# Macaron block with ternary gated feed-forward and grouped-query causal attention

A Trainium2 kernel in raw Bass, and a series of changes to it. Each change is traced through the code, then its result is given.

The kernel runs a feed-forward phase, causal attention and a second feed-forward phase over eight chunks of 512 rows, with `x` held on chip throughout. PE does the projections, scores and transposes into eight PSUM banks, which the phases reuse under different names (`U`, `GT`, `SM`, `ST`, `PV`, `MI`). The scalar engine does activations and copies, the vector engine does row maxima, residuals and normalisation, Pool does causal masks, low parts and output additions, and SP moves data by DMA. Attention takes four sequences per pair and four head groups per sequence, so group n = 4 * b + g runs from 0 to 63. Each engine has its own program, and counting semaphores are the only order between them.

## The inputs

The reference program's inputs, by name, type and shape:

~~~text
L0_attn_x: float32 [16, 256, 256]
L0_attn_Wq: float32 [16, 256, 16]
L0_attn_bq: float32 [16, 16]
L0_attn_Wk: float32 [4, 256, 16]
L0_attn_bk: float32 [4, 16]
L0_attn_Wv: float32 [4, 256, 16]
L0_attn_bv: float32 [4, 16]
L0_ffn_W_up: float32 [1024, 256]
L0_ffn_W_gate: float32 [1024, 256]
L0_ffn_W_down: float32 [256, 1024]
~~~

## The kernel

This version passes the check below. Parts that the changes do not touch are left out, as marked.

~~~python
from contextlib import ExitStack
import concourse.bass as bass
from concourse import mybir
P = 128
ALU = mybir.AluOpType
ACT = mybir.ActivationFunctionType
AXX = mybir.AxisListType.X
F32 = mybir.dt.float32
F16 = mybir.dt.float16
U32 = mybir.dt.uint32
I32 = mybir.dt.int32
RMAX = bass.bass_isa.ReduceOp.max
LN_EPS = 1e-5
QUANT_EPS = 1e-8
MASKED = -1e30
QK_BOUND = 2048.0
MAX_UNIT = 4096.0
MAX_UNIT_TWICE = 0x6C006C00
EXPONENT_BITS = 0x7F800000
RSQRT_GUESS = 0x5F3759DF
RSTD_STEPS = 12
BATCHES = [[(0, 0), (0, 1)], [(0, 2)], [(0, 3), (0, 4)], [(0, 5), (0, 6)], [(1, 0), (1, 1)], [(0, 7), (1, 2)],
           [(1, 3), (1, 4)], [(1, 5), (1, 6)], [(1, 7), (2, 0)], [(2, 1), (2, 2)], [(2, 3), (2, 4)], [(2, 5), (2, 6)],
           [(2, 7)]]
def macaron_block(nc, heads, x_in, w_qkv, b_qkv, w_up_t, w_gate_t, w_down_t, out):
    NB, S, D = x_in.shape
    H, G, DH = heads
    HPG = H // G
    F = w_up_t.shape[1]
    ND = D // P
    NE = F // P
    TC = 512
    TT = TC // P
    NC = NB * S // TC
    BC = TC // S
    QT = S // P
    NT = NC * TT
    HH = H // 2
    VW = 32
# ... lines 40 to 42 left out
    q_scr = nc.dram_tensor("q_scratch", (2, 2, DH, H // 2, 2, TC), F16)
    k_scr = nc.dram_tensor("k_scratch", (2, 2, 2, DH, G, TC), F16)
    with ExitStack() as ctx:
        def sb(name, shape, dt=F32):
            return ctx.enter_context(nc.sbuf_tensor(name, shape, dt))
        def sem(name):
            return ctx.enter_context(nc.semaphore(name))
# ... lines 50 to 72 left out
        NB_LN = len(BATCHES)
# ... lines 74 to 101 left out
        bank = [ctx.enter_context(nc.psum_tensor(f"bank{i}", [P, 512], F32)) for i in range(8)]
        U, GT, ACC, TR = bank[0:2], bank[2:4], bank[4:6], bank[6:8]
        SM, ST, PV, MI = bank[0:3], bank[3:5], bank[5], bank[6:8]
        MT = PV[:, S:2 * S]
        FIRST_MT = ST[0][:, 0:S]
# ... lines 107 to 110 left out
        pool_self = sem("pool_self")
        abs_ready = sem("abs_ready")
        wsum_ready = sem("wsum_ready")
        dve_self = sem("dve_self")
        tern_ready = sem("tern_ready")
        thr_ready = sem("thr_ready")
        most_ready = sem("most_ready")
        bound_ready = sem("bound_ready")
        attn_w_ready = sem("attn_w_ready")
        ln_stats, ln_mv, ln_rstd = sem("ln_stats"), sem("ln_mv"), sem("ln_rstd")
        xn_ready = sem("xn_ready")
        shift_ready = sem("shift_ready")
        tr_ready = sem("tr_ready")
        xnh_ready, xnl_ready = sem("xnh_ready"), sem("xnl_ready")
        xh_ready, xl_ready = sem("xh_ready"), sem("xl_ready")
        u_ready, g_ready = sem("u_ready"), sem("g_ready")
        silu_ready, hid_ready = sem("silu_ready"), sem("hid_ready")
        hh_ready, hl_ready = sem("hh_ready"), sem("hl_ready")
        acc_ready, res_done = sem("acc_ready"), sem("res_done")
        xT_ready = sem("xT_ready")
        qkv_ready = sem("qkv_ready")
        qkv_hi, qkv_lo = sem("qkv_hi"), sem("qkv_lo")
        vT_ready, vtr_ready, val_ready = sem("vT_ready"), sem("vtr_ready"), sem("val_ready")
        scr_written = sem("scr_written")
        st_loaded = [[sem(f"st_loaded{n}{seq}") for seq in range(2)] for n in range(2)]
# ... lines 136 to 138 left out
        st_ready, exp_done, prob_ready = sem("st_ready"), sem("exp_done"), sem("prob_ready")
        pv_ready, oT_ready = sem("pv_ready"), sem("oT_ready")
        otr_ready, rec_ready, onorm_ready = sem("otr_ready"), sem("rec_ready"), sem("onorm_ready")
        xadd_done = sem("xadd_done")
        out_done = sem("out_done")
        dve_passed, pe_passed = sem("dve_passed"), sem("pe_passed")
        pool_passed, sp_passed = sem("pool_passed"), sem("sp_passed")
        N_SCR, N_ST = 4, 4
        def batch_of(q):
            place = (q // NC, q % NC)
            n = [place in batch for batch in BATCHES].index(True)
            return n, TT * BATCHES[n].index(place)
        NG = NB * G
        def half_of(w, half):
            return w.rearrange("p (t n) -> p t n", n=F)[:, :, half * F // 2:(half + 1) * F // 2]
        block = ctx.enter_context(nc.Block())
        @block.sync
        def _(sp):
            def load_weights(m, w):
                for half in range(2):
                    sp.dma_start(w_raw[:, m, half * F:(half + 1) * F].rearrange("p (t n) -> p t n", n=w.shape[1]),
                                 w.rearrange("(a t p) n -> a p t n", a=2, p=P)[half]).then_inc(ld_w[m][half], 16)
            sp.dma_start(x[:, 0:TT, :], x_dram[:, 0:TT, :]).then_inc(ld_x0, 16)
            sp.dma_start(x[:, TT:2 * TT, :], x_dram[:, TT:2 * TT, :]).then_inc(ld_x1, 16)
            load_weights(0, w_up_t)
            load_weights(1, w_gate_t)
            load_weights(2, w_down_t)
            sp.dma_start(wqkv[:, :, :], w_qkv.rearrange("(t p) n -> p t n", p=P)).then_inc(ld_attn, 16)
            sp.dma_start(b_col[:, :], b_qkv).then_inc(ld_attn, 16)
            sp.dma_start(x[:, 2 * TT:NT, :], x_dram[:, 2 * TT:NT, :]).then_inc(ld_xr, 16)
            def x_parts(n, par):
                if not isinstance(n, int) or n > 1:
                    sp.wait_ge(g_ready, NE * (n - 1))
                    sp.sem_inc(sp_passed)
# ... lines 173 to 177 left out
            def write_keys(c, par):
                sp.wait_ge(qkv_lo, 3 * c + 1)
                for twice in range(2):
                    sp.dma_start(k_scr[par, :, twice].rearrange("a d g t -> (d g) a t"),
                                 k_hl[G * DH:P, :, :]).then_inc(scr_written, 16)
            def write_queries(c, par, m):
                sp.wait_ge(qkv_lo, 3 * c + m + 2)
                sp.dma_start(q_scr[par, :, :, :, m].rearrange("a d h t -> (d h) a t"),
                             q_hl[:, :, m, :]).then_inc(scr_written, 16)
# ... lines 187 to 195 left out
            def load_max(b, k, half):
                par, seq = k // 2 % 2, k % 2
                sp.wait_ge(mxlo_ready, 2 * b + half + 1)
                heads, cols = slice(half * HH, (half + 1) * HH), slice(seq * S, (seq + 1) * S)
                for part in range(2):
                    sp.dma_start(q_st[64 + part:65 + part, par, heads, cols],
                                 mx_hl[:, half, part, :]).then_inc(mx_loaded[half], 16)
# ... lines 203 to 243 left out
            x_parts(NC + 1, 1)
            def store(t0, n):
                sp.wait_ge(res_done, 2 + NT + t0 + n)
                sp.dma_start(out_dram[:, bass.ds(t0, n), :], x[:, bass.ds(t0, n), :]).then_inc(out_done, 16)
            for i in range(NC // 2 - 1):
                for par in range(2):
# ... lines 250 to 256 left out
        def _(pool):
            steps = [0]
            def step(ins):
                steps[0] += 1
                ins.then_inc(pool_self, 1)
                pool.wait_ge(pool_self, steps[0])
            step(pool.memset(ident32[:, :], 0.0))
            step(pool.affine_select(out=ident32[:, :], in_=ident32[:, :], compare_op=ALU.not_equal, fill=1.0,
                                    base=0, pattern=[[-1, P]], channel_multiplier=1))
            pool.memset(ones[:, :], 1.0).then_inc(const_ready, 1)
            pool.wait_ge(const_ready, 1)
            step(pool.memset(k_st[64:P, :, :, :].bitcast(U32), 0))
# ... lines 269 to 272 left out
            def causal(n, par):
                pool.wait_ge(exp_done, 3 * n + 3)
                pool.sem_inc(pool_passed)
                early = prob[:, par, 0:2, :].rearrange("p i (h q) -> p (i h) q", q=S)[:, :, 0:P]
                late = prob[:, par, 2, :].rearrange("p (h q) -> p h q", q=P)
                pool.affine_select(out=early, in_=early, compare_op=ALU.is_ge, fill=0.0, base=0,
                                   pattern=[[0, HPG], [1, P]], channel_multiplier=-1)
                pool.affine_select(out=late, in_=late, compare_op=ALU.is_ge, fill=0.0, base=0,
                                   pattern=[[0, HPG], [1, P]], channel_multiplier=-1).then_inc(prob_ready, 1)
            def max_rest(b, half):
                pool.wait_ge(mx_ready, 2 * b + half + 1)
                if not isinstance(b, int) or b > 0:
                    pool.wait_ge(mx_loaded[half], 32 * b)
                pool.tensor_tensor(mx_hl[:, half, 1, :], mx_32[:, half, :], mx_hl[:, half, 0, :],
                                   ALU.subtract).then_inc(mxlo_ready, 1)
            def attention_pair(pair, last):
                c0 = 2 * pair
                for k in range(4):
                    b, odd = 2 * c0 + k, k % 2
                    c = c0 + k // 2
                    for g in range(G):
                        end = last and k == 3
                        if odd and g in (2, 3):
                            add_output(b - 1, g - 2, 3 - g)
                        if not (end and g == 3):
                            causal(4 * b + g + 1, (g + 1) % 2)
                        if g in (0, 2) and not end:
                            max_rest(b + 1, g // 2)
                    if last and k == 3:
                        normed_parts(NC + 1, 2 * NC + 1, xnl_ready, NC)
                    if odd:
                        add_output(b, 0, 0)
                        add_output(b, 1, 1)
            def add_output(b, n, qt):
                pool.wait_ge(onorm_ready, 2 * b + n + 3)
                tile = x[:, 2 * b + qt, :]
                pool.tensor_tensor(tile, tile, o_norm[:, qt, :], ALU.add).then_inc(xadd_done, 1)
            def normed_chunk(q, last_read, count):
                n, at = batch_of(q)
                pool.wait_ge(ln_rstd, RSTD_STEPS * (n + 1))
                pool.wait_ge(last_read, count)
                for t in range(TT):
                    ins = pool.tensor_scalar(xn[:, t, :], x[:, TT * (q % NC) + t, :], mv[:, n, at + t, 0:1],
                                             rstd[:, n, at + t:at + t + 1], ALU.subtract, ALU.mult)
                ins.then_inc(xn_ready, 1)
            def low_part(n, q):
                pool.wait_ge(xnh_ready, n)
                pool.wait_ge(xn_ready, q + 1)
                pool.wait_ge(xl_ready, 16 * n)
                pool.tensor_tensor(xnl[:, :, :], xn[:, :, :], xnh[:, :, :], ALU.subtract).then_inc(xnl_ready, 1)
            def normed_parts(n, q, last_read, count):
                normed_chunk(q, last_read, count)
                pool.wait_ge(xn_ready, q + 1)
                pool.wait_ge(xh_ready, 16 * n)
                pool.tensor_copy(xnh[:, :, :], xn[:, :, :]).then_inc(xnh_ready, 1)
                low_part(n, q)
            low_part(1, 1)
            step(pool.memset(val[:, :, :, :, :], 0.0))
            pool.memset(val[:, :, :, :, DH:DH + 1], 1.0).then_inc(const_ready, 1)
            pool.wait_ge(const_ready, 2)
            pool.memset(o_norm[:, :, :], 0.0).then_inc(xadd_done, 2)
            pool.wait_ge(xadd_done, 2)
            low_part(2, 2)
            pool.wait_ge(xnl_ready, 2)
            pool.memset(q_st[64:P, :, :, :].bitcast(U32), 0).then_inc(const_ready, 1)
            pool.wait_ge(const_ready, 3)
            for c in range(3, NC - 1):
                low_part(c, c)
            pool.wait_ge(most_ready, 1)
            pool.partition_all_reduce(qk_bound[:, :], qk_most[:, :], P, RMAX).then_inc(bound_ready, 1)
            low_part(NC - 1, NC - 1)
            normed_chunk(NC, xnl_ready, NC - 1)
            normed_chunk(NC + 1, tr_ready, 4)
            max_rest(0, 0)
            max_rest(0, 1)
            causal(0, 0)
            for i in range(NC // 2 - 1):
                attention_pair(i, False)
            attention_pair(NC // 2 - 1, True)
            for c in range(2, NC):
                low_part(NC + c, 2 * NC + c)
        @block.scalar
        def _(act):
            def abs_sum(m, half):
                act.wait_ge(ld_w[m][half], 16)
                if m or half:
                    act.wait_ge(abs_ready, 2 * m + half)
                act.activation(w_abs[:, 0:F], w_raw[:, m, half * F:(half + 1) * F], ACT.Abs,
                               accum_out=w_sum[:, m, half:half + 1]).then_inc(abs_ready, 1)
            def first_x_high(d):
                act.wait_ge(tr_ready, d + 1)
                act.activation(xh[:, 0, :, d, :], TR[d][:, :].rearrange("p (t q) -> p t q", t=TT),
                               ACT.Copy).then_inc(xh_ready, 16 // ND)
            def feed_forward(ph):
                def chunk(c, par, beside=None):
# ... lines 368 to 380 left out
                def first_chunk(e):
                    if e < 2:
                        abs_sum(2, e)
                    if e in (2, 3):
# ... lines 385 to 388 left out
                        if e == 3:
                            ins.then_inc(xn_ready, 1)
                def next_normed(c, begin):
                    n, (k, at) = NC * ph + c, batch_of(2 * NC * ph + c)
                    def part(e):
                        if e == begin:
                            act.wait_ge(shift_ready, k + 1)
                            act.wait_ge(xh_ready, 16 * n)
                            for t in range(TT):
                                ins = act.activation(xnh[:, t, :], x[:, TT * c + t, :], ACT.Identity,
                                                     scale=rstd[:, k, at + t:at + t + 1], bias=shift[:, k, at + t:at + t + 1])
                            ins.then_inc(xnh_ready, 1)
                        if e == begin + 1:
                            if n > 1:
                                act.wait_ge(xnl_ready, n - 1)
                            for t in range(TT):
                                ins = act.activation(xn[:, t, :], x[:, TT * c + t, :], ACT.Identity,
                                                     scale=rstd[:, k, at + t:at + t + 1], bias=shift[:, k, at + t:at + t + 1])
                            ins.then_inc(xn_ready, 1)
                    return part
                def hidden_high(s, par, e):
                    act.wait_ge(hid_ready, s + 1)
                    act.activation(hh[:, par, e, :], hid[:, e % 4, :], ACT.Copy).then_inc(hh_ready, 1)
                def attention_start(e):
                    if e == 0:
# ... lines 414 to 427 left out
            def xT_copy(c, tiles=range(ND)):
                for d in tiles:
                    act.wait_ge(tr_ready, 2 * (c + 1) + d + 1)
                    act.activation(xT[:, d, :], MI[d][:, :], ACT.Copy).then_inc(xT_ready, 1)
            def key_high(c):
                act.wait_ge(qkv_ready, 3 * c + 1)
                if isinstance(c, int) and c == 0:
                    act.wait_ge(attn_w_ready, 3)
                else:
                    act.wait_ge(scr_written, 16 * N_SCR * c)
                act.activation(k_hl[G * DH:P, 0, :], MI[0][G * DH:P, :], ACT.Identity,
                               bias=b_col[G * DH:P, 0:1]).then_inc(qkv_hi, 1)
            def values(c):
                act.wait_ge(qkv_ready, 3 * c + 1)
                act.activation(vT[:, :], MI[0][0:G * DH, :], ACT.Identity, bias=b_col[0:G * DH, 0:1]).then_inc(vT_ready, 1)
            def query_high(c, m):
                act.wait_ge(qkv_ready, 3 * c + m + 2)
                act.activation(q_hl[:, 0, m, :], MI[1 - m][:, :], ACT.Identity,
                               bias=b_col[:, m + 1:m + 2]).then_inc(qkv_hi, 1)
            def val_copy(c, par):
                act.wait_ge(vtr_ready, c + 1)
                act.activation(val[:, par, :, :, 0:DH],
                               MI[1][:, 0:TT * G * DH].rearrange("p (t g d) -> p t g d", t=TT, g=G),
                               ACT.Copy).then_inc(val_ready, 1)
            def max_copy(b, half):
                act.wait_ge(mxT_ready, 2 * b + half + 1)
                if not (isinstance(b, int) and b == 0):
                    act.wait_ge(mx_loaded[half], 32 * b)
                maxima = FIRST_MT if isinstance(b, int) and b + half == 0 else MT
                act.activation(mx_hl[:, half, 0, :], maxima[0:HH, :], ACT.Copy, scale=-1.0 / MAX_UNIT)
                act.activation(mx_32[:, half, :], maxima[0:HH, :], ACT.Copy,
                               scale=-1.0 / MAX_UNIT).then_inc(mx_ready, 1)
            def exps(n, place, parts):
                for i in parts:
                    act.wait_ge(st_ready, 3 * n + i + 1)
                    act.activation(prob[:, place % 2, i, :], ST[(3 * place + i) % 2][:, :], ACT.Exp,
                                   scale=qk_scale[:, 4:5]).then_inc(exp_done, 1)
            def attention_pair(pair, last):
                c0 = 2 * pair
                for k in range(4):
                    b, odd = 2 * c0 + k, k % 2
                    c, par = c0 + k // 2, k // 2
                    for g in range(G):
                        n, end = 4 * b + g, last and k == 3
                        ahead = (n + 1, 4 * k + g + 1)
                        if not (end and g == 3):
                            exps(*ahead, range(0, 1))
                        if not last:
                            if not odd and g == 2:
                                key_high(c + 2)
                            if not odd and g == 3:
                                query_high(c + 2, 0)
                            if odd and g == 1:
                                query_high(c + 2, 1)
                        if not (end and g == 3):
                            exps(*ahead, range(1, 3))
                        if not odd and g == 0 and not last:
                            xT_copy(c + 2, range(0, 1))
                        if end and g == 3:
                            act.activation(silu[:, 1, 0:1], silu[:, 1, 0:1], ACT.Silu)
                        act.wait_ge(pv_ready, n + 1)
                        if g in (0, 2) and not end:
                            max_copy(b + 1, g // 2)
                        act.activation(oT[:, odd, g, :], PV[:, 0:S], ACT.Copy).then_inc(oT_ready, 1)
                        if odd and g == 3 and not last:
                            val_copy(c + 2, par)
                        if not odd and g == 0 and not last:
                            xT_copy(c + 2, range(1, 2))
                        if not odd and g == 2 and not last:
                            values(c + 2)
                        if not last and (odd, g) in NORM_PLACES:
                            normed_tile(NC + c + 3, 2 * c + 8, NORM_PLACES.index((odd, g)))
            NORM_PLACES = [(0, 1), (0, 3), (1, 1), (1, 3)]
            def normed_tile(q, count, t):
                k, at = batch_of(q)
                if t == 0:
                    act.wait_ge(shift_ready, k + 1)
                    act.wait_ge(tr_ready, count)
                ins = act.activation(xn[:, t, :], x[:, TT * (q % NC) + t, :], ACT.Identity,
                                     scale=rstd[:, k, at + t:at + t + 1], bias=shift[:, k, at + t:at + t + 1])
                if t == TT - 1:
                    ins.then_inc(xn_ready, 1)
            def attention():
                xT_copy(1)
                act.activation(silu[:, 0, 0:1], silu[:, 0, 0:1], ACT.Exp)
                for t in range(TT):
                    normed_tile(NC + 2, 6, t)
                key_high(1)
                values(1)
                query_high(1, 0)
                max_copy(0, 0)
                query_high(1, 1)
                max_copy(0, 1)
                val_copy(1, 1)
                act.sem_inc(oT_ready)
                exps(0, 0, range(3))
                for i in range(NC // 2 - 1):
                    attention_pair(i, False)
                attention_pair(NC // 2 - 1, True)
            act.wait_ge(const_ready, 1)
            act.activation(silu[:, 1, 0:1], ones[:, 0:1], ACT.Silu)
            for m in range(2):
                for half in range(2):
# ... lines 531 to 537 left out
        def _(dve):
            steps = [0]
            def step(ins):
                steps[0] += 1
                ins.then_inc(dve_self, 1)
                dve.wait_ge(dve_self, steps[0])
# ... lines 544 to 550 left out
            def ternary(m, half):
                cols = slice(half * F // 2, (half + 1) * F // 2)
                raw, neg = half_of(w_raw[:, m, :], half), w_neg[2 * half + m]
                step(dve.tensor_scalar(neg, raw, w_thr[:, m, 1:2], None, ALU.is_lt))
                dve.scalar_tensor_tensor(out=(wT_up, wT_gate)[m][:, :, cols], in0=raw, scalar=w_thr[:, m, 0:1],
                                         in1=neg, op0=ALU.is_gt, op1=ALU.subtract).then_inc(tern_ready, 1)
            def ternary_down(half):
                raw, neg = w_raw[:, 2, half * F:(half + 1) * F], w_neg[2 + half].rearrange("p e n -> p (e n)")
                dve.wait_ge(tern_ready, 4)
                step(dve.tensor_scalar(neg, raw, w_thr[:, 2, 1:2], None, ALU.is_lt))
                dve.scalar_tensor_tensor(out=wT_down[:, half * 4:half * 4 + 4, :].rearrange("p e n -> p (e n)"), in0=raw,
                                         scalar=w_thr[:, 2, 0:1], in1=neg, op0=ALU.is_gt,
                                         op1=ALU.subtract).then_inc(tern_ready, 1)
            counted = {"stats": 0, "moments": 0}
            def ln_stats_of(q, tiles):
# ... lines 566 to 604 left out
            def ln_shift(n):
                w = TT * len(BATCHES[n])
                dve.wait_ge(ln_rstd, RSTD_STEPS * (n + 1))
                dve.scalar_tensor_tensor(out=shift[:, n, 0:w], in0=mv[:, n, 0:w, 0], scalar=-1.0, in1=rstd[:, n, 0:w],
                                         op0=ALU.mult, op1=ALU.mult).then_inc(shift_ready, 1)
            def ln_first():
                dve.wait_ge(ld_x0, 16)
# ... lines 612 to 618 left out
                for t in range(TT):
                    ins = dve.tensor_scalar(xn[:, t, :], x[:, t, :], mv[:, 0, t, 0:1], rstd[:, 0, t:t + 1],
                                            ALU.subtract, ALU.mult)
                ins.then_inc(xn_ready, 1)
            def first_x_low(d):
                dve.wait_ge(xh_ready, 16 // ND * (d + 1))
                dve.tensor_tensor(xl[:, 0, :, d, :], TR[d][:, :].rearrange("p (t q) -> p t q", t=TT), xh[:, 0, :, d, :],
                                  ALU.subtract).then_inc(xl_ready, 16 // ND)
            def feed_forward(ph):
                def norm_beside(c, e):
# ... lines 629 to 639 left out
                    def rstd_in(n, first_e):
                        if first_e <= e < first_e + 2:
                            ln_rstd_steps(n, range(6 * (e - first_e), 6 * (e - first_e) + 6))
# ... lines 643 to 666 left out
                def chunk(c, par, down, beside=None):
                    first = c == 0
                    for e in range(NE):
# ... lines 670 to 674 left out
                        dve.scalar_tensor_tensor(out=hid[:, e % 4, :], in0=silu[:, e % 2, :], scalar=h_unit[:, 0:1],
                                                 in1=GT[e % 2][:, :], op0=ALU.mult, op1=ALU.mult).then_inc(hid_ready, 1)
                        if e:
                            hidden_low(s - 1, par, e - 1)
# ... lines 679 to 685 left out
                def hidden_low(s, par, e):
                    dve.wait_ge(hh_ready, s + 1)
                    dve.tensor_tensor(hl[:, par, e, :], hid[:, e % 4, :], hh[:, par, e, :],
                                      ALU.subtract).then_inc(hl_ready, 1)
                def residual(c, t):
                    dve.wait_ge(acc_ready, NT * ph + TT * c + t + 1)
                    tile = x[:, TT * c + t, :]
                    dve.scalar_tensor_tensor(out=tile, in0=ACC[t % 2][:, 0:D], scalar=y_scale[:, 1:2], in1=tile,
                                             op0=ALU.mult, op1=ALU.add).then_inc(res_done, 1)
                def start(e):
                    if e == 0:
                        ternary(1, 1)
                    if e == 1:
                        for t in range(TT):
                            ins = dve.tensor_scalar(xnh[:, t, :], x[:, TT + t, :], mv[:, 0, TT + t, 0:1],
                                                    rstd[:, 0, TT + t:TT + t + 1], ALU.subtract, ALU.mult)
                        ins.then_inc(xnh_ready, 1)
                    if e == 3:
                        scale_of(2)
# ... lines 705 to 708 left out
                def next_norm(e):
                    if e == 0:
                        projection_scales()
                    if e == 1:
                        scale_projections()
                def attention_start(e):
                    if e == 2:
                        key_low(0)
                    if e in (3, 4):
                        query_low(0, e - 3)
# ... lines 719 to 737 left out
            def projection_ends(e):
# ... lines 739 to 747 left out
                if e == 5:
                    dve.scalar_tensor_tensor(out=qk_most[:, :], in0=qk_ends[:, 1, :], scalar=-1.0, in1=qk_ends[:, 0, :],
                                             op0=ALU.mult, op1=ALU.max).then_inc(most_ready, 1)
            def projection_scales():
                dve.wait_ge(bound_ready, 1)
# ... lines 753 to 761 left out
                dve.tensor_scalar(qk_scale[:, 4:5], qk_scale[:, 6:7], float(DH) ** -0.5, None,
                                  ALU.mult).then_inc(attn_w_ready, 1)
            def scale_projections():
                dve.wait_ge(attn_w_ready, 1)
                dve.tensor_scalar(wqkv[:, :, P:3 * P], wqkv[:, :, P:3 * P], qk_scale[:, 2:3], None, ALU.mult)
                dve.tensor_scalar(wqkv[:, :, G * DH:P], wqkv[:, :, G * DH:P], qk_scale[:, 3:4], None,
                                  ALU.mult).then_inc(attn_w_ready, 1)
                dve.tensor_scalar(b_col[:, 1:3], b_col[:, 1:3], qk_scale[:, 2:3], None, ALU.mult)
                dve.tensor_scalar(b_col[G * DH:P, 0:1], b_col[G * DH:P, 0:1], qk_scale[G * DH:P, 3:4], None,
                                  ALU.mult).then_inc(attn_w_ready, 1)
            def key_low(c):
                dve.wait_ge(qkv_hi, 3 * c + 1)
                dve.scalar_tensor_tensor(out=k_hl[G * DH:P, 1, :], in0=MI[0][G * DH:P, :], scalar=b_col[G * DH:P, 0:1],
                                         in1=k_hl[G * DH:P, 0, :], op0=ALU.add, op1=ALU.subtract).then_inc(qkv_lo, 1)
            def query_low(c, m):
                dve.wait_ge(qkv_hi, 3 * c + m + 2)
                dve.scalar_tensor_tensor(out=q_hl[:, 1, m, :], in0=MI[1 - m][:, :], scalar=b_col[:, m + 1:m + 2],
                                         in1=q_hl[:, 0, m, :], op0=ALU.add, op1=ALU.subtract).then_inc(qkv_lo, 1)
            def row_max(n, seq_par, g, i, batch=0, steps=()):
                dve.wait_ge(sm_ready, 3 * n + i + 1)
                heads = range(HPG) if i == 2 else range(2 * i, 2 * i + 2)
                size, qt = (P, 0) if i == 2 else (S, 1)
                for j in heads:
                    cols = slice((j - heads[0]) * size, (j - heads[0] + 1) * size)
                    h = HPG * g + j
                    ins = dve.tensor_tensor_reduce(sm_out[:, i, cols], SM[i][:, cols], mask[:, S - size:S], 1.0, MASKED,
                                                   ALU.add, ALU.max, rowmax[:, seq_par, qt, h:h + 1])
                    if j == heads[-1]:
                        ins.then_inc(sm_done, 1)
                    else:
                        at = j // 2 if i < 2 else j // 2 + 2
                        if i < 2 or j != 1:
                            ln_rstd_steps(batch, steps[at:at + 1])
            def normalise(b, n, qt):
                heads = MI[qt][:, :].rearrange("p (h w) -> p h w", w=VW)
                dve.wait_ge(otr_ready, 2 * b + n + 1)
                dve.reciprocal(o_rec[:, qt, :], heads[:, :, DH]).then_inc(rec_ready, 1)
                dve.wait_ge(rec_ready, 2 * b + n + 1)
                dve.wait_ge(xadd_done, 2 * b + 2 - n)
                dve.tensor_tensor(o_norm[:, qt, :].rearrange("p (h d) -> p h d", d=DH), heads[:, :, 0:DH],
                                  o_rec[:, qt, :].unsqueeze(2).to_broadcast([P, H, DH]),
                                  ALU.mult).then_inc(onorm_ready, 1)
            def first_parts():
                dve.wait_ge(xn_ready, 2 * NC + 1)
                dve.wait_ge(xh_ready, 16 * NC)
                dve.tensor_copy(xnh[:, :, :], xn[:, :, :]).then_inc(xnh_ready, 1)
                dve.wait_ge(xl_ready, 16 * NC)
                dve.wait_ge(xnh_ready, NC)
                dve.tensor_tensor(xnl[:, :, :], xn[:, :, :], xnh[:, :, :], ALU.subtract).then_inc(xnl_ready, 1)
            def attention_pair(pair, last):
                c0 = 2 * pair
                for k in range(4):
# ... lines 814 to 835 left out
                                    ln_moments(q)
                            if not odd and not last:
                                if g == 2 and i == 2:
                                    key_low(c + 2)
                                if g == 3 and i == 2:
                                    query_low(c + 2, 0)
                            if odd and g == 1 and i == 2 and not last:
                                query_low(c + 2, 1)
                            if last and k == 2 and g == 1 and i == 0:
                                first_parts()
                            if odd and g in (1, 3) and i == 0:
                                normalise(b - 1, g // 2, 1 - g // 2)
                    if odd:
                        if not (last and k == 3):
                            row_max(4 * b + 10, (k + 2) % 2, 2, 0)
                        normalise(b, 0, 0)
                        normalise(b, 1, 1)
            def first_row_max(n):
                if n == 0:
                    dve.wait_ge(const_ready, 2)
                for i in range(3):
                    row_max(n, n // G, n % G, i)
            def attention():
                for n in (4, 5):
                    first_row_max(n)
                row_max(6, 1, 2, 0)
                dve.wait_ge(val_ready, 2)
                dve.memset(o_rec[:, 0, 0:1], 0.0).then_inc(onorm_ready, 2)
                for i in range(NC // 2 - 1):
                    attention_pair(i, False)
                attention_pair(NC // 2 - 1, True)
# ... lines 867 to 882 left out
        def _(pe):
# ... lines 884 to 891 left out
            def x_transposes(q, ready):
                pe.wait_ge(xn_ready, q + 1)
                for d in range(ND):
                    for ready_sem, count in ready[d]:
                        pe.wait_ge(ready_sem, count)
                    for t in range(TT):
                        ins = pe.transpose(TR[d][:, t * P:(t + 1) * P], xn[:, t, d * P:(d + 1) * P], ident32[:, :])
                    ins.then_inc(tr_ready, 1)
            def up_or_gate(s, e, par, gate):
                w, banks, done = (wT_gate, GT, g_ready) if gate else (wT_up, U, u_ready)
                if not (isinstance(s, int) and s < 2):
                    pe.wait_ge(hid_ready if gate else silu_ready, s - 1)
                for d in range(ND):
                    for part in (xh, xl):
                        ins = pe.matmul(banks[e % 2][:, :], w[:, d, e * P:(e + 1) * P], part[:, par, :, d, :],
                                        start=(d == 0 and part is xh), stop=(d == ND - 1 and part is xl))
                ins.then_inc(done, 1)
            def feed_forward(ph):
# ... lines 910 to 917 left out
                    if half:
                        ins.then_inc(acc_ready, 1)
                def chunk(c, par, down, beside=None):
                    n = NC * ph + c
                    first = isinstance(c, int) and c == 0
                    pe.wait_ge(xh_ready, 16 * (n + 1))
                    pe.wait_ge(xl_ready, 16 * (n + 1))
                    for e in range(NE):
                        s = 64 * ph + NE * c + e
                        for gate in range(2):
                            if ph == 0 and first and e == 4:
                                pe.wait_ge(tern_ready, 3 + gate)
                            if not (first and e == 0) and not (ph == 0 and first and e == 1):
                                up_or_gate(s, e, par, gate)
                            if ph == 0 and first and e == 0:
                                pe.wait_ge(tern_ready, 1 + gate)
                                up_or_gate(0, 0, par, gate)
                                up_or_gate(1, 1, par, gate)
                        if ph == 0 and first and e == 2:
                            weight_sum(2)
                        if down:
                            if e < 2:
                                pe.wait_ge(hl_ready, s - 4 + 3 * e)
                            if ph == 0 and c == 1 and e < 2:
                                pe.wait_ge(tern_ready, 5 + e)
# ... lines 943 to 945 left out
                def next_norm(e):
                    if e == 7:
                        x_transposes(NC, [[], []])
# ... lines 949 to 996 left out
            def project_all(c, m):
                for part in range(2 * ND):
                    project(c, m, part)
# ... lines 1000 to 1028 left out
            def scores(n, b, k, g, parts=range(3)):
                par, seq = k // 2 % 2, k % 2
                if g % 2 == 0 and 0 in parts:
                    pe.wait_ge(mx_loaded[g // 2], 32 * (b + 1))
                at, heads = seq * S, slice(HPG * g, HPG * (g + 1))
                for i in parts:
                    if not (isinstance(n, int) and n == 0 and i < 2):
                        pe.wait_ge(exp_done, 3 * n + i - 1)
                    if i < 2:
                        keys, queries = at, q_st[:, par, HPG * g + 2 * i:HPG * g + 2 * i + 2, at:at + S]
                    else:
                        keys, queries = at + P, q_st[:, par, heads, at + P:at + S]
                    pe.matmul(ST[(3 * (4 * k + g) + i) % 2][:, :], k_st[:, par, g, keys:keys + P], queries,
                              start=True, stop=True).then_inc(st_ready, 1)
            def outputs(n, k, g):
# ... lines 1044 to 1050 left out
                for j in range(HPG):
                    rows = slice(VW * j, VW * (j + 1))
                    ins = pe.matmul(PV[rows, P:S], val[:, par, QT * seq + 1, g, :],
                                    prob[:, g % 2, 2, j * P:(j + 1) * P], start=False, stop=True,
                                    tile_position=(0, VW * j))
                ins.then_inc(pv_ready, 1)
            def output_transposes(b, k, qt, last_reader):
                pe.wait_ge(oT_ready, G * (b + 1) + 1)
                pe.wait_ge(*last_reader)
                for g in range(G):
                    ins = pe.transpose(MI[qt][:, g * P:(g + 1) * P], oT[:, k % 2, g, qt * P:(qt + 1) * P], ident32[:, :])
                ins.then_inc(otr_ready, 1)
            PLACES = [(1, 1), (1, 2), (1, 3), (2, 0), (2, 1), (2, 2), (3, 0), (3, 1), (3, 2), (4, 0), (4, 2), (5, 0)]
            def attention_pair(pair, last):
                c0 = 2 * pair
                for k in range(4):
                    b, odd = 2 * c0 + k, k % 2
                    c, par = c0 + k // 2, k // 2
                    for g in range(G):
# ... lines 1070 to 1072 left out
                        def projection(place):
                            if (4 * odd + g, place) in PLACES and not last:
                                at = PLACES.index((4 * odd + g, place))
                                project(c + 2, at // 4, at % 4)
# ... lines 1077 to 1087 left out
                        projection(1)
                        if not (end and g == 3):
                            scores(*following, range(1, 2))
                        if ahead:
                            max_scores(*lead, range(2, 3))
                        projection(2)
                        if not odd and g == 0 and not last:
                            x_transposes(NC + c + 2, [[(onorm_ready, 2 * b + 1)], [(onorm_ready, 2 * b + 2)]])
                        if odd and g in (0, 2):
                            i = g // 2
                            output_transposes(b - 1, k - 1, 1 - i, (qkv_lo, 3 * (c + 2) + 2 + i) if not last else
                                              (onorm_ready, 2 * b - i))
                        if not (end and g == 3):
                            scores(*following, range(2, 3))
                        if end and g > 1:
                            if g == 2:
                                pe.wait_ge(xh_ready, 16 * (NC + 1))
                                pe.wait_ge(xl_ready, 16 * (NC + 1))
                            up_or_gate(64, 0, 0, g == 3)
                        if g == 0 and not odd:
                            pe.wait_ge(val_ready, c + 1)
                        pe.wait_ge(oT_ready, n + 1)
                        if g in (0, 2) and not end:
                            max_transposes(b + 1, k + 1, g // 2)
                        outputs(n, k, g)
                        if odd and g == 3 and not last:
                            val_transposes(c + 2, (onorm_ready, 2 * b + 1))
                        projection(3)
                        if odd and g == 3:
                            if not end:
                                max_scores(n + 7, k + 2, 2, range(0, 1))
                            output_transposes(b, k, 0, (onorm_ready, 2 * b + 2))
                            output_transposes(b, k, 1, (onorm_ready, 2 * b + 1) if last else (val_ready, c + 3))
            def attention():
                pe.wait_ge(st_loaded[0][1], 16 * N_ST)
                max_scores(4, 1, 0)
                pe.wait_ge(res_done, NT + 2)
                max_transposes(0, 0, 1)
                val_transposes(1, (qkv_lo, 5))
                scores(0, 0, 0, 0)
                max_scores(5, 1, 1)
                max_scores(6, 1, 2, range(0, 1))
                pe.wait_ge(val_ready, 2)
                for i in range(NC // 2 - 1):
                    attention_pair(i, False)
                attention_pair(NC // 2 - 1, True)
# ... lines 1134 to 1140 left out
def kernel(L0_attn_x, L0_attn_Wq, L0_attn_bq, L0_attn_Wk, L0_attn_bk, L0_attn_Wv, L0_attn_bv,
# ... lines 1142 to 1159 left out
    for name, a in laid.items():
        a = _np.ascontiguousarray(a)
        arrays[f"in_{name}_dram"] = a
        args.append(nc.dram_tensor(f"in_{name}_dram", a.shape, _mybir.dt.from_np(a.dtype), kind="ExternalInput").ap())
    out = nc.dram_tensor("out_0_dram", x.shape, _mybir.dt.from_np(x.dtype), kind="ExternalOutput").ap()
# ... lines 1165 to 1168 left out
~~~

## The check

Each version is built for the chip and then run in the instruction-level simulator with its race detector on. The run must end, and the outputs must be finite and agree with the reference within bounds. A version can fail by a data race (a PSUM bank conflict among them), a semaphore race, a deadlock, NaN or inf, wrong values, a read of memory that it has not written, or a refusal by the build. The simulator fills memory that was never written with NaN and refuses most reads of bytes that still belong to an earlier tile.

## Change 1, to the kernel above

~~~diff
--- before.py
+++ after.py
@@ -497,7 +497,7 @@
                             values(c + 2)
                         if not last and (odd, g) in NORM_PLACES:
                             normed_tile(NC + c + 3, 2 * c + 8, NORM_PLACES.index((odd, g)))
-            NORM_PLACES = [(0, 1), (0, 3), (1, 1), (1, 3)]
+            NORM_PLACES = [(0, 3), (1, 0), (1, 2), (1, 3)]
             def normed_tile(q, count, t):
                 k, at = batch_of(q)
                 if t == 0:
~~~

The change moves the four places in the scalar engine's `attention_pair` at which `normed_tile` writes the tiles of `xn`, so three of them come later and the last stays at `(1, 3)`. Two things are to be checked: whether the waits on `tr_ready` and `shift_ready` at the first tile cover all four writes of `xn`, and whether `xn_ready` reaches each `x_transposes` without a circular wait.

In `normed_tile` only `t == 0` waits: `shift_ready` at `k + 1` and `tr_ready` at `2 * c + 8`. The new list still ascends, so `(0, 3)` gives t = 0, and `(1, 0)`, `(1, 2)` and `(1, 3)` follow it in the scalar engine's program. The earlier reader of `xn` is `x_transposes(NC + c + 2)`, which adds two to `tr_ready` and brings it to 2c + 8: six from the first chunk, NC and NC + 1, then two per chunk. All four writes lie behind that count.

`x_transposes(NC + c + 3)` runs at g == 0 of chunk c + 1 and waits for `xn_ready` at NC + c + 4; for c = 5 `first_parts()` waits for that count instead. That increment belongs to `t == TT - 1`, still at `(1, 3)` of chunk c. At `(0, 3)` the scalar engine has passed `pv_ready` 8c + 4, and PE issued the transposes before those outputs, so `tr_ready` is met. The `shift_ready` wait only moves later in the same program. No instruction gains a wait, and no circle can form.

Verdict: it passes the check.

Result: the version passed the check.

## Change 2, to the kernel above

~~~diff
--- before.py
+++ after.py
@@ -120,6 +120,7 @@
         ln_stats, ln_mv, ln_rstd = sem("ln_stats"), sem("ln_mv"), sem("ln_rstd")
         xn_ready = sem("xn_ready")
         shift_ready = sem("shift_ready")
+        xn_centred = sem("xn_centred")
         tr_ready = sem("tr_ready")
         xnh_ready, xnl_ready = sem("xnh_ready"), sem("xnl_ready")
         xh_ready, xl_ready = sem("xh_ready"), sem("xl_ready")
@@ -299,7 +300,7 @@
                         if g in (0, 2) and not end:
                             max_rest(b + 1, g // 2)
                     if last and k == 3:
-                        normed_parts(NC + 1, 2 * NC + 1, xnl_ready, NC)
+                        normed_parts(NC + 1, 2 * NC + 1, TT, xnl_ready, NC)
                     if odd:
                         add_output(b, 0, 0)
                         add_output(b, 1, 1)
@@ -307,24 +308,36 @@
                 pool.wait_ge(onorm_ready, 2 * b + n + 3)
                 tile = x[:, 2 * b + qt, :]
                 pool.tensor_tensor(tile, tile, o_norm[:, qt, :], ALU.add).then_inc(xadd_done, 1)
-            def normed_chunk(q, last_read, count):
+            centred = [0]
+            def centre_chunk(q, t0, last_read, count):
                 n, at = batch_of(q)
                 pool.wait_ge(ln_rstd, RSTD_STEPS * (n + 1))
                 pool.wait_ge(last_read, count)
-                for t in range(TT):
-                    ins = pool.tensor_scalar(xn[:, t, :], x[:, TT * (q % NC) + t, :], mv[:, n, at + t, 0:1],
-                                             rstd[:, n, at + t:at + t + 1], ALU.subtract, ALU.mult)
-                ins.then_inc(xn_ready, 1)
+                pool.tensor_tensor(xn[:, :, :], x[:, t0:t0 + TT, :], mv[:, n, at:at + TT, 0:1].to_broadcast([P, TT, D]),
+                                   ALU.subtract).then_inc(xn_centred, 1)
+                centred[0] += 1
+            def scale_chunk(q):
+                n, at = batch_of(q)
+                pool.wait_ge(xn_centred, centred[0])
+                pool.tensor_tensor(xn[:, :, :], xn[:, :, :], rstd[:, n, at:at + TT].unsqueeze(2).to_broadcast([P, TT, D]),
+                                   ALU.mult).then_inc(xn_ready, 1)
+            def normed_chunk(q, t0, last_read, count):
+                centre_chunk(q, t0, last_read, count)
+                scale_chunk(q)
             def low_part(n, q):
                 pool.wait_ge(xnh_ready, n)
                 pool.wait_ge(xn_ready, q + 1)
                 pool.wait_ge(xl_ready, 16 * n)
                 pool.tensor_tensor(xnl[:, :, :], xn[:, :, :], xnh[:, :, :], ALU.subtract).then_inc(xnl_ready, 1)
-            def normed_parts(n, q, last_read, count):
-                normed_chunk(q, last_read, count)
-                pool.wait_ge(xn_ready, q + 1)
+            def normed_parts(n, q, t0, last_read, count):
+                centre_chunk(q, t0, last_read, count)
+                k, at = batch_of(q)
+                pool.wait_ge(xn_centred, centred[0])
                 pool.wait_ge(xh_ready, 16 * n)
-                pool.tensor_copy(xnh[:, :, :], xn[:, :, :]).then_inc(xnh_ready, 1)
+                pool.tensor_tensor(xnh[:, :, :], xn[:, :, :], rstd[:, k, at:at + TT].unsqueeze(2).to_broadcast([P, TT, D]),
+                                   ALU.mult).then_inc(xnh_ready, 1)
+                pool.wait_ge(xnh_ready, n)
+                scale_chunk(q)
                 low_part(n, q)
             low_part(1, 1)
             step(pool.memset(val[:, :, :, :, :], 0.0))
@@ -341,9 +354,11 @@
             pool.wait_ge(most_ready, 1)
             pool.partition_all_reduce(qk_bound[:, :], qk_most[:, :], P, RMAX).then_inc(bound_ready, 1)
             low_part(NC - 1, NC - 1)
-            normed_chunk(NC, xnl_ready, NC - 1)
-            normed_chunk(NC + 1, tr_ready, 4)
+            normed_chunk(NC, 0, xnl_ready, NC - 1)
+            normed_chunk(NC + 1, TT, tr_ready, 4)
+            centre_chunk(NC + 2, 2 * TT, tr_ready, 6)
             max_rest(0, 0)
+            scale_chunk(NC + 2)
             max_rest(0, 1)
             causal(0, 0)
             for i in range(NC // 2 - 1):
@@ -510,8 +525,6 @@
             def attention():
                 xT_copy(1)
                 act.activation(silu[:, 0, 0:1], silu[:, 0, 0:1], ACT.Exp)
-                for t in range(TT):
-                    normed_tile(NC + 2, 6, t)
                 key_high(1)
                 values(1)
                 query_high(1, 0)
~~~

The change splits the Pool normalisation into a centring and a scaling over whole chunks, counted by `xn_centred`, and moves chunk `NC + 2` from the scalar engine to Pool. Two things are to be checked: whether `scale_chunk` overwrites `xn` only after every instruction reading the centred values has finished, and whether the waits around `max_rest(0, 0)` let `scale_chunk(NC + 2)` complete without a circular wait.

`scale_chunk` waits for `xn_centred` at `centred[0]`: 1, 2 and 3 for chunks NC, NC + 1 and NC + 2, and 4 in `normed_parts`. Each count is raised by that chunk's `centre_chunk`. Besides `scale_chunk` itself, only the product into `xnh` reads centred values. It raises `xnh_ready` to NC + 1, and `pool.wait_ge(xnh_ready, n)` stands between it and `scale_chunk(q)`. Other readers wait for `xn_ready` at q + 1, which the scaling raises. The overwrite follows every centred read.

`centre_chunk(NC + 2, 2 * TT, tr_ready, 6)` needs PE's transposes of chunk NC + 1, which `xT_copy(1)` awaits too, and `ln_rstd` 72 of batch 5, which the first feed-forward's last chunk shares. Then `max_rest(0, 0)` needs `mx_ready` 1, and b == 0 skips its `mx_loaded` wait. The scalar engine reaches `max_copy(0, 0)` through `xT_copy(1)`, `key_high(1)`, `values(1)` and `query_high(1, 0)`, which all serve chunk 1. `xn_ready` NC + 3 is first awaited inside `attention_pair`, after `scores(0, 0, 0, 0)`. Those scores need `mx_loaded[0]` 32, which `max_rest(0, 0)` feeds before the scaling. The path is a line, not a circle.

Verdict: it passes the check.

Result: the version passed the check.

## Change 3, on top of change 2

~~~diff
--- before.py
+++ after.py
@@ -512,7 +512,7 @@
                             values(c + 2)
                         if not last and (odd, g) in NORM_PLACES:
                             normed_tile(NC + c + 3, 2 * c + 8, NORM_PLACES.index((odd, g)))
-            NORM_PLACES = [(0, 1), (0, 3), (1, 1), (1, 3)]
+            NORM_PLACES = [(0, 3), (1, 0), (1, 2), (1, 3)]
             def normed_tile(q, count, t):
                 k, at = batch_of(q)
                 if t == 0:
@@ -525,6 +525,8 @@
             def attention():
                 xT_copy(1)
                 act.activation(silu[:, 0, 0:1], silu[:, 0, 0:1], ACT.Exp)
+                for t in range(TT):
+                    normed_tile(NC + 2, 6, t)
                 key_high(1)
                 values(1)
                 query_high(1, 0)
~~~

The change adds four `normed_tile(NC + 2, 6, t)` calls to the scalar engine's `attention`, keeps Pool's `centre_chunk` and `scale_chunk` calls, and moves three entries of `NORM_PLACES`. Two things are to be checked: whether all writes of `xn` for chunk `NC + 2` are ordered against each other by a semaphore, and whether each `xn_ready` count awaited by `x_transposes` stands for the chunk it reads.

Chunk NC + 2 lies in batch 5. On Pool, `centre_chunk(NC + 2, 2 * TT, tr_ready, 6)` writes all four tiles of `xn` once `ln_rstd` is 72 and `tr_ready` is 6. On the scalar engine, `normed_tile(NC + 2, 6, t)` writes the same tiles once `shift_ready` is 6 and `tr_ready` is 6. `shift_ready` 6 comes from `ln_shift` on the vector engine, which itself waits only for `ln_rstd` 72. `xn_centred` is awaited by Pool alone, and the centring waits for no scalar-engine count. The same transposes release both writers, and nothing orders one against the other. The scalar engine's write of `xn[:, 0, :]` races with Pool's centring, and Pool may then scale finished values again.

For the second place, each chunk q should bring `xn_ready` to q + 1. Chunk NC + 2 now raises it twice, in `scale_chunk` and at `t == TT - 1`, so the 12 awaited by `x_transposes(NC + 3)` no longer stands for that chunk. This second fault lies inside the pair loop; the racing writes come before it.

Verdict: it fails with a data race.

Result: the version failed with a data race.

~~~text
RaceCondition: Single-core race (core 0)
WRITE(xn) without proper synchronization with prior op WRITE(xn) which is Pool instruction #31, but this WRITE is only synchronized with Pool instructions through #30.
Prior Instruction I-520 :  PL TensorTensor wait:S[tr_ready]>=6 out=[dt.float32@xn_set:[[1024, 128], [1, 1024]]] in=[dt.float32@x_set+2048:[[8192, 128], [1, 1024]], dt.float32@mv_set+88:[[208, 128], [2, 4], [0, 256]]] op=AluOpType.subtract  update:S[xn_centred]++1
Current Instruction I-1411 : ACT Activation wait:S[tr_ready]>=6 out=[dt.float32@xn_set:[[1024, 128], [1, 256]]] in=[dt.float32@x_set+2048:[[8192, 128], [1, 256]], dt.float32@shift_set+44:[[104, 128], [1, 1]], dt.float32@rstd_set+44:[[104, 128], [1, 1]], 0] func=ActivationFunctionType.Identity 
~~~

## Change 4, on top of change 2

~~~diff
--- before.py
+++ after.py
@@ -152,6 +152,8 @@
         NG = NB * G
         def half_of(w, half):
             return w.rearrange("p (t n) -> p t n", n=F)[:, :, half * F // 2:(half + 1) * F // 2]
+        def copied_by_vector(last, k, g):
+            return last and (k == 3 or (k == 2 and g == 3))
         block = ctx.enter_context(nc.Block())
         @block.sync
         def _(sp):
@@ -503,7 +505,8 @@
                         act.wait_ge(pv_ready, n + 1)
                         if g in (0, 2) and not end:
                             max_copy(b + 1, g // 2)
-                        act.activation(oT[:, odd, g, :], PV[:, 0:S], ACT.Copy).then_inc(oT_ready, 1)
+                        if not copied_by_vector(last, k, g):
+                            act.activation(oT[:, odd, g, :], PV[:, 0:S], ACT.Copy).then_inc(oT_ready, 1)
                         if odd and g == 3 and not last:
                             val_copy(c + 2, par)
                         if not odd and g == 0 and not last:
@@ -512,7 +515,7 @@
                             values(c + 2)
                         if not last and (odd, g) in NORM_PLACES:
                             normed_tile(NC + c + 3, 2 * c + 8, NORM_PLACES.index((odd, g)))
-            NORM_PLACES = [(0, 1), (0, 3), (1, 1), (1, 3)]
+            NORM_PLACES = [(0, 3), (1, 0), (1, 2), (1, 3)]
             def normed_tile(q, count, t):
                 k, at = batch_of(q)
                 if t == 0:
@@ -858,6 +861,9 @@
                                 first_parts()
                             if odd and g in (1, 3) and i == 0:
                                 normalise(b - 1, g // 2, 1 - g // 2)
+                        if copied_by_vector(last, k, g):
+                            dve.wait_ge(pv_ready, 4 * b + g + 1)
+                            dve.tensor_copy(oT[:, odd, g, :], PV[:, 0:S]).then_inc(oT_ready, 1)
                     if odd:
                         if not (last and k == 3):
                             row_max(4 * b + 10, (k + 2) % 2, 2, 0)
@@ -940,7 +946,7 @@
                         for gate in range(2):
                             if ph == 0 and first and e == 4:
                                 pe.wait_ge(tern_ready, 3 + gate)
-                            if not (first and e == 0) and not (ph == 0 and first and e == 1):
+                            if not (first and e == 0) and not (first and e == 1 and (ph == 0 or gate == 0)):
                                 up_or_gate(s, e, par, gate)
                             if ph == 0 and first and e == 0:
                                 pe.wait_ge(tern_ready, 1 + gate)
@@ -1112,11 +1118,11 @@
                                               (onorm_ready, 2 * b - i))
                         if not (end and g == 3):
                             scores(*following, range(2, 3))
-                        if end and g > 1:
-                            if g == 2:
+                        if end and g > 0:
+                            if g == 1:
                                 pe.wait_ge(xh_ready, 16 * (NC + 1))
                                 pe.wait_ge(xl_ready, 16 * (NC + 1))
-                            up_or_gate(64, 0, 0, g == 3)
+                            up_or_gate(64 + g // 3, g // 3, 0, g == 2)
                         if g == 0 and not odd:
                             pe.wait_ge(val_ready, c + 1)
                         pe.wait_ge(oT_ready, n + 1)
~~~

The change moves the last five `oT` copies to the vector engine, shifts `NORM_PLACES`, and issues the second feed-forward's first matmuls earlier, including the up product for `e == 1`. Two things are to be checked: whether each `oT_ready` count stands for finished copies across both engines, and whether the `ACT.Silu` write of `silu[:, 1, 0:1]` is ordered before the next write of `silu[:, 1, :]`.

`copied_by_vector` holds for n = 59 to 63. `act.sem_inc(oT_ready)` plus one per copy makes the count n + 2 after copy n. `outputs(n, k, g)` follows `pe.wait_ge(oT_ready, n + 1)`, and the vector copy waits for `pv_ready` n + 1. Copy 59 therefore starts after the scalar engine's copy 58, and one copy at most is open. The counts hold.

The lone `ACT.Silu` writes `silu[:, 1, 0:1]` at n = 63 and raises nothing. The copy behind it, which would have raised `oT_ready`, now belongs to the vector engine. The next write of `silu[:, 1, :]` is for s = 65. Its input `U[1]` comes from `up_or_gate(65, 1, 0, False)`, now issued at g == 3 with `silu_ready` 64 as its own wait. The slot's last reader, the product for s = 63, gave `hid_ready` 64. The first feed-forward already reached both counts, so neither passes through the lone write. The Trainium skill's VectorE page reports a ScalarE accumulator output read stale by the next ScalarE instruction without a semaphore, so queue order is not completion. The two writes race.

Verdict: it fails with a data race.

Result: the version failed with a data race.

~~~text
RaceCondition: Single-core race (core 0)
WRITE(silu) without proper synchronization with prior op WRITE(silu) which is Activation instruction #586, but this WRITE is only synchronized with Activation instructions through #585.
Prior Instruction I-2179 : ACT Activation wait:S[pv_ready]>=63 out=[dt.float32@silu_set+512:[[1024, 128], [1, 1]]] in=[dt.float32@silu_set+512:[[1024, 128], [1, 1]], 0, 1, 0] func=ActivationFunctionType.Silu 
Current Instruction I-2186 : ACT Activation wait:S[hid_ready]>=64 out=[dt.float32@silu_set+512:[[1024, 128], [1, 512]]] in=[dt.float32@bank1_set:[[512, 128], [1, 512]], 0, dt.float32@w_scale_set:[[3, 128], [1, 1]], 0] func=ActivationFunctionType.Silu  update:S[silu_ready]++1
~~~

## Change 5, on top of change 2

~~~diff
--- before.py
+++ after.py
@@ -152,6 +152,8 @@
         NG = NB * G
         def half_of(w, half):
             return w.rearrange("p (t n) -> p t n", n=F)[:, :, half * F // 2:(half + 1) * F // 2]
+        def copied_by_vector(last, k, g):
+            return last and (k == 3 or (k == 2 and g == 3))
         block = ctx.enter_context(nc.Block())
         @block.sync
         def _(sp):
@@ -499,11 +501,12 @@
                         if not odd and g == 0 and not last:
                             xT_copy(c + 2, range(0, 1))
                         if end and g == 3:
-                            act.activation(silu[:, 1, 0:1], silu[:, 1, 0:1], ACT.Silu)
+                            act.activation(hid[:, 3, 0:1], ones[:, 0:1], ACT.Silu)
                         act.wait_ge(pv_ready, n + 1)
                         if g in (0, 2) and not end:
                             max_copy(b + 1, g // 2)
-                        act.activation(oT[:, odd, g, :], PV[:, 0:S], ACT.Copy).then_inc(oT_ready, 1)
+                        if not copied_by_vector(last, k, g):
+                            act.activation(oT[:, odd, g, :], PV[:, 0:S], ACT.Copy).then_inc(oT_ready, 1)
                         if odd and g == 3 and not last:
                             val_copy(c + 2, par)
                         if not odd and g == 0 and not last:
@@ -512,7 +515,7 @@
                             values(c + 2)
                         if not last and (odd, g) in NORM_PLACES:
                             normed_tile(NC + c + 3, 2 * c + 8, NORM_PLACES.index((odd, g)))
-            NORM_PLACES = [(0, 1), (0, 3), (1, 1), (1, 3)]
+            NORM_PLACES = [(0, 3), (1, 0), (1, 2), (1, 3)]
             def normed_tile(q, count, t):
                 k, at = batch_of(q)
                 if t == 0:
@@ -858,6 +861,9 @@
                                 first_parts()
                             if odd and g in (1, 3) and i == 0:
                                 normalise(b - 1, g // 2, 1 - g // 2)
+                        if copied_by_vector(last, k, g):
+                            dve.wait_ge(pv_ready, 4 * b + g + 1)
+                            dve.tensor_copy(oT[:, odd, g, :], PV[:, 0:S]).then_inc(oT_ready, 1)
                     if odd:
                         if not (last and k == 3):
                             row_max(4 * b + 10, (k + 2) % 2, 2, 0)
~~~

The change moves the last five `oT` copies to the vector engine, shifts `NORM_PLACES`, and makes the lone `ACT.Silu` activation read `ones` and write `hid[:, 3, 0:1]`. Two things are to be checked: whether that write is ordered against all other accesses of `hid[:, 3, :]`, and whether `oT_ready`, now raised by two engines, counts only finished copies in the order PE expects.

`hid[:, 3, :]` last served s = 63: the vector engine's product, `hidden_high`, then `hidden_low`, which waits for that copy. At n = 60 PE waits for `onorm_ready` 30, raised by the vector engine deep in attention, behind all its first feed-forward work. PE's later outputs raise `pv_ready` to 63, which the scalar engine awaits at g == 2 before the lone Silu. The next write of the slot is the product for s = 67. Before it, the vector engine's `hidden_low` for s = 65 waits for `hh_ready` 66, raised by a scalar-engine copy queued behind the Silu in a FIFO. `ones` was awaited through `const_ready` 1. Both sides are ordered.

One initial increment and one per copy make `oT_ready` n + 2 after copy n. The vector engine takes n = 59 to 63 and waits for `pv_ready` n + 1. PE issues `outputs(n, k, g)` only after `oT_ready` n + 1, so copy 59 follows the scalar engine's copy 58. Copies never overlap, and the final `output_transposes` count, 65, means all 64.

Verdict: it passes the check.

Result: the version passed the check.
